# A change to a kernel

A Trainium2 kernel in Tile for eight cores. Each change is traced through the code before it is run; then its result is given, and at the end why.

## The inputs

From the reference program:

~~~python
kernel_name = 'mk_macaron_d1_jaxref_r8_1ba0fc'
_drawn_inputs = setup_float32
def setup_float32(seed: int=0):
    np.random.seed(seed)
    _w = jnp.asarray
    def _L0_attn_setup():
        import jax, jax.numpy as jnp
        import numpy as np
        DIM = 128
        HEADS = 16
        DIM_HEAD = 64
        INNER = HEADS * DIM_HEAD
        EPS = 1e-10
        def safe_softmax(s):
            m = jnp.max(s, axis=-1, keepdims=True)
            e = jnp.exp(s - m)
            return e / (jnp.sum(e, axis=-1, keepdims=True) + EPS)
        key = jax.random.key(0)
        ks = jax.random.split(key, 6)
        B, N = (4, 256)
        x = jax.random.normal(ks[0], (B, N, DIM), dtype=jnp.float32)
        s_in = 1.0 / np.sqrt(DIM)
        s_inner = 1.0 / np.sqrt(INNER)
        Wq = jax.random.uniform(ks[1], (INNER, DIM), jnp.float32, -s_in, s_in)
        Wk = jax.random.uniform(ks[2], (INNER, DIM), jnp.float32, -s_in, s_in)
        Wv = jax.random.uniform(ks[3], (INNER, DIM), jnp.float32, -s_in, s_in)
        Wo = jax.random.uniform(ks[4], (DIM, INNER), jnp.float32, -s_inner, s_inner)
        bo = jax.random.uniform(ks[5], (DIM,), jnp.float32, -s_inner, s_inner)
        return {'x': x, 'Wq': Wq, 'Wk': Wk, 'Wv': Wv, 'Wo': Wo, 'bo': bo}
    _L0_attn_in = _L0_attn_setup()
    def _L0_ffn_setup():
        import jax, jax.numpy as jnp
        import numpy as np
        TOP_K = 8
        key = jax.random.key(0)
        k0, k1, k2, k3, k4 = jax.random.split(key, 5)
        B, S, D, E, F = (4, 256, 128, 64, 96)
        scale = 0.02
        return {'hidden_states': jax.random.normal(k0, (B, S, D), dtype=jnp.float32), 'gate_w': jax.random.normal(k1, (E, D), dtype=jnp.float32) * scale, 'gate_proj': jax.random.normal(k2, (E, D, F), dtype=jnp.float32) * scale, 'up_proj': jax.random.normal(k3, (E, D, F), dtype=jnp.float32) * scale, 'down_proj': jax.random.normal(k4, (E, F, D), dtype=jnp.float32) * scale}
    _L0_ffn_in = _L0_ffn_setup()
    _d = {'L0_attn_x': _L0_attn_in['x'], 'L0_attn_Wq': _L0_attn_in['Wq'], 'L0_attn_Wk': _L0_attn_in['Wk'], 'L0_attn_Wv': _L0_attn_in['Wv'], 'L0_attn_Wo': _L0_attn_in['Wo'], 'L0_attn_bo': _L0_attn_in['bo'], 'L0_ffn_gate_w': _L0_ffn_in['gate_w'], 'L0_ffn_gate_proj': _L0_ffn_in['gate_proj'], 'L0_ffn_up_proj': _L0_ffn_in['up_proj'], 'L0_ffn_down_proj': _L0_ffn_in['down_proj']}
    _x0 = _d['L0_attn_x']
    _d['L0_attn_x'] = jax.random.normal(jax.random.fold_in(jax.random.key(0), 1), (16, 256, 128), dtype=_x0.dtype)
    del _x0
    return _d
def setup_float32(seed=0):
    import zlib
    import numpy as np
    out = dict(_drawn_inputs(seed))
    spreads = {}
    factors = {'L0_attn_Wq': 4.633,
     'L0_attn_Wk': 4.598,
     'L0_attn_bo': 2.804,
     'L0_ffn_gate_w': 8.0,
     'L0_ffn_gate_proj': 8.0,
     'L0_ffn_up_proj': 8.0,
     'L0_ffn_down_proj': 8.0}
    for name, (base, spread) in spreads.items():
        noise = np.random.default_rng([zlib.crc32(name.encode()), seed]).standard_normal(out[name].shape)
        drawn = base * np.exp(spread * noise) if base else spread * noise
        out[name] = jnp.asarray(drawn.astype(out[name].dtype))
    for name, factor in factors.items():
        out[name] = (out[name] * factor).astype(out[name].dtype)
    return out
def setup_inputs():
    return {k: jnp.asarray(v).astype(jnp.bfloat16) for k, v in setup_float32(0).items()}
~~~

## The kernel

This version passes the check below.

~~~python
from itertools import islice, zip_longest
from concourse import mybir
import concourse.bass as bass
from concourse.masks import make_identity
ACT = mybir.ActivationFunctionType
ALU = mybir.AluOpType
AX = mybir.AxisListType
ET = mybir.EngineType
BF = mybir.dt.bfloat16
F32 = mybir.dt.float32
PSUM = bass.MemoryType.PSUM
NCORES = 8
E, F, D = 64, 96, 128
NJ, NC3 = 16, 3
LN_EPS = 1e-5
SM_EPS = 1e-10
def input_shard_spec():
    return {"L0_attn_x": (("core_a", "core_b", "hbm"), None, None)}
def kernel(tc, ins, outs):
    nc = tc.nc
    out = outs[0][:, :, :]
    ins = {k: v[tuple(slice(None) for _ in v.shape)] for k, v in ins.items()}
    x_in = ins["L0_attn_x"]
    wg_in = ins["L0_ffn_gate_proj"]
    wu_in = ins["L0_ffn_up_proj"]
    wd_in = ins["L0_ffn_down_proj"]
    with (
        tc.sbuf_pool(name="const", bufs=1) as cp,
        tc.sbuf_pool(name="work", bufs=2) as wp,
        tc.tile_pool(name="psA", bufs=6, space=PSUM) as psA,
        tc.tile_pool(name="psY", bufs=2, space=PSUM) as psY,
        tc.manual_schedule(engines={ET.SP, ET.Activation}),
    ):
        def spdma(out, in_):
            return nc.sync.dma_start(out=out, in_=in_)
        xb = cp.tile([128, 2, 2, D], BF, name="xb")
        for b in range(2):
            spdma(xb[:, b], x_in[b].rearrange("(p c) d -> p c d", c=2))
        gwn = cp.tile([E, D], BF, name="gwn")
        spdma(gwn[:], ins["L0_ffn_gate_w"][:, :])
        wg = cp.tile([128, E * F], BF, name="wg")
        wu = cp.tile([128, E * F], BF, name="wu")
        wd = cp.tile([128, NJ, NC3 * D], BF, name="wd")
        wd_v = wd_in.rearrange("e f d -> (e f d)").rearrange("(j p q) -> p j q", p=128, q=NC3 * D)
        def load_gu(e0, e1):
            for w, src in ((wg, wg_in), (wu, wu_in)):
                spdma(w[:, e0 * F:e1 * F].rearrange("p (e f) -> p e f", f=F),
                      src[e0:e1].rearrange("e d f -> d e f"))
        def load_d(j0, j1):
            spdma(wd[:, j0:j1], wd_v[:, j0:j1])
        load_gu(0, 4)
        load_gu(4, 12)
        load_gu(12, 24)
        load_gu(24, 32)
        load_d(0, 3)
        load_gu(32, 40)
        warm = cp.tile([128, 1], F32, name="warm")
        nc.vector.memset(warm[:], 0.0)
        nc.scalar.activation(warm[:], warm[:], ACT.Silu)
        id32 = cp.tile([128, 128], F32, name="id32")
        make_identity(nc, id32[:])
        idb = cp.tile([128, 128], BF, name="idb")
        nc.scalar.copy(idb[:], id32[:])
        onec = cp.tile([128, 1], BF, name="onec")
        nc.vector.memset(onec[:], 1.0)
        mhalf = cp.tile([128, 1], F32, name="mhalf")
        nc.vector.memset(mhalf[:], -0.5)
        ones1 = cp.tile([1, 128], BF, name="ones1")
        nc.vector.memset(ones1[:], 1.0)
        vt = [cp.tile([128, 2, 16, 65], BF, name=f"v{b}") for b in range(2)]
        for b in range(2):
            nc.gpsimd.memset(vt[b][:, :, :, 64:65], 1.0)
        gwT = cp.tile([128, E], F32, name="gwT")
        zz = cp.tile([128, 512], BF, name="zz")
        nc.vector.memset(zz[:], 0.0)
        for _ in range(11):
            pz = psA.tile([128, 512], F32, name="pz", tag="a")
            nc.tensor.matmul(pz[:], lhsT=zz[:, 0:128], rhs=zz[:], start=True, stop=True)
        pace = [1]
        def W(k):
            for _ in range(k * pace[0]):
                yield
        def flat(ap):
            return ap.rearrange("p a t -> p (a t)")
        def layernorm(x, xh, C, lw=2):
            st = wp.tile([128, C, 6], F32, name=f"st{C}")
            mv = wp.tile([128, C, 2], F32, name=f"mv{C}")
            for c in range(C):
                nc.vector.bn_stats(st[:, c], x[:, c])
            for c in range(C):
                nc.vector.bn_aggr(mv[:, c], st[:, c])
            rs = wp.tile([128, C], F32, name=f"rs{C}")
            nc.vector.tensor_scalar(rs[:], mv[:, :, 1], LN_EPS, None, ALU.add)
            for k in range(0, C, 2):
                nc.gpsimd.tensor_tensor(out=rs[:, k:k + 2], in0=rs[:, k:k + 2], in1=mhalf[:].to_broadcast([128, 2]),
                                        op=ALU.pow)
            yield from W(lw)
            for c in range(C):
                nc.vector.tensor_scalar(xh[:, c], x[:, c], mv[:, c, 0:1], rs[:, c:c + 1], ALU.subtract, ALU.mult)
        def route_x(x, xT, C, box, lw=2, lx=1):
            xh = wp.tile([128, C, D], F32, name=f"xh{C}")
            yield from layernorm(x, xh, C, lw)
            yield from W(lx)
            xT32 = wp.tile([128, C, 128], F32, name=f"xT32{C}")
            for k in range(0, C, 2):
                pt = psA.tile([128, 2, 128], F32, name="pt", tag="a")
                for c in range(2):
                    nc.tensor.transpose(pt[:, c], xh[:, k + c], id32[:])
                nc.scalar.copy(xT[:, 128 * k:128 * k + 256], flat(pt[:]))
                nc.vector.tensor_copy(xT32[:, k:k + 2], pt[:])
            box.append(xT32)
        def route_w(xT32, C, tagn, post, exp=False, lag=2):
            pl = psA.tile([128, C, E], F32, name="pl", tag="a")
            for c in range(C):
                nc.tensor.matmul(pl[:, c], lhsT=xT32[:, c], rhs=gwT[:], start=True, stop=True)
            lg = wp.tile([128, C, E], F32, name=f"lg{C}")
            nc.vector.tensor_copy(lg[:], pl[:])
            m8 = wp.tile([128, C, 8], F32, name=f"m8{C}")
            lr = wp.tile([128, C, E], F32, name=f"lr{C}")
            nm = wp.tile([128, C], F32, name=f"nm{C}")
            th = wp.tile([128, C, E], F32, name=f"th{C}")
            ee = wp.tile([128, C, E], F32, name=f"ee{C}")
            for c in range(C):
                nc.vector.max(m8[:, c], lg[:, c])
            nc.vector.tensor_scalar(nm[:], m8[:, :, 0], -1.0 if exp else -0.5, None, ALU.mult)
            yield from W(1)
            for c in range(C):
                nc.scalar.activation(th[:, c], lg[:, c], ACT.Exp if exp else ACT.Tanh, bias=nm[:, c:c + 1],
                                     scale=1.0 if exp else 0.5)
                nc.vector.match_replace(lr[:, c], m8[:, c], lg[:, c], -3.0e38)
            nc.vector.tensor_tensor(out=lr[:], in0=lr[:], in1=lg[:], op=ALU.not_equal)
            yield from W(1)
            if exp:
                nc.vector.tensor_tensor(out=ee[:], in0=th[:], in1=lr[:], op=ALU.mult)
            else:
                nc.vector.tensor_scalar(lg[:], th[:], -1.0, 1.0, ALU.mult, ALU.add)
                nc.vector.scalar_tensor_tensor(ee[:], th[:], 1.0, lr[:], ALU.add, ALU.mult)
                for k in range(0, C, 2):
                    nc.vector.reciprocal(lg[:, k:k + 2], lg[:, k:k + 2])
                yield from W(1)
                nc.vector.tensor_tensor(out=ee[:], in0=ee[:], in1=lg[:], op=ALU.mult)
            sm = wp.tile([128, C], F32, name=f"sm{C}")
            nc.vector.tensor_reduce(out=sm[:], in_=ee[:], axis=AX.X, op=ALU.add)
            nc.vector.reciprocal(sm[:], sm[:])
            cw = wp.tile([128, C, E], BF, name=f"cw{C}")
            for c in range(C):
                nc.vector.tensor_scalar(cw[:, c], ee[:, c], sm[:, c:c + 1], 0.5, ALU.mult, ALU.mult)
            yield from W(lag)
            pc = psA.tile([E, C, 128], BF, name="pc", tag="a")
            for c in range(C):
                nc.tensor.transpose(pc[:, c], cw[:, c], idb[:])
            cwT = wp.tile([E, C * 128], BF, name=f"cwT{C}")
            nc.vector.tensor_copy(cwT[:], flat(pc[:]))
            dr = nc.dram_tensor(f"cw_{tagn}", [E, C * 128], BF)
            spdma(dr[:, :], cwT[:])
            post(dr)
        def spread(dr, wb):
            for i in range(4):
                spdma(wb[32 * i:32 * i + 32], dr[i::4, :].unsqueeze(0).to_broadcast([32, NJ, 256]))
        wgv = wg[:].rearrange("p (j i c) -> p j c i", c=NC3, i=128)
        wuv = wu[:].rearrange("p (j i c) -> p j c i", c=NC3, i=128)
        class Ffn:
            def __init__(self, units, xT, wb, y, done, pool_of, sfx="", su_bufs=11, h_bufs=10, early=False):
                self.units, self.xT, self.wb, self.y, self.done = units, xT, wb, y, done
                self.pool_of, self.sfx, self.su_bufs, self.h_bufs, self.early = pool_of, sfx, su_bufs, h_bufs, early
                self.su, self.h = {}, {}
            def gu(self, n, m):
                j, b = self.units[n]
                if m == 0 and n not in self.su:
                    self.su[n] = wp.tile([128, 6, 256], BF, name="su" + self.sfx, bufs=self.su_bufs)
                g = psA.tile([128, 512], F32, name="g", tag="a")
                u = psA.tile([128, 512], F32, name="u", tag="a")
                for w, p in ((wgv, g), (wuv, u)):
                    if b is None:
                        nc.tensor.matmul(p[:], lhsT=w[:, j, m], rhs=self.xT[:], start=True, stop=True)
                    else:
                        for k in range(2):
                            q = 2 * m + k
                            nc.tensor.matmul(p[:, 256 * k:256 * k + 256], lhsT=w[:, 2 * j + q // 3, q % 3],
                                             rhs=self.xT[:, 256 * b:256 * b + 256], start=True, stop=True)
                s = wp.tile([128, 512], BF, name="s", bufs=4)
                nc.scalar.activation(s[:], g[:], ACT.Silu)
                so = flat(self.su[n][:, 2 * m:2 * m + 2])
                if m == 2 or (self.early and 3 * n + m < 7):
                    ub = wp.tile([128, 512], BF, name="ub", bufs=3)
                    nc.scalar.copy(ub[:], u[:])
                    (nc.gpsimd if self.early and n < 5 else nc.vector).tensor_mul(so, s[:], ub[:])
                else:
                    nc.vector.tensor_mul(so, s[:], u[:])
            def jb(self, v, i):
                j, b = self.units[v]
                return (j, i) if b is None else (2 * j + i, b)
            def hm(self, v, i):
                jj, bb = self.jb(v, i)
                assert bb + (0 if self.early else 2) in ready
                sv = self.su[v][:, i::2] if self.units[v][1] is None else self.su[v][:, 3 * i:3 * i + 3]
                if (v, i) not in self.h:
                    self.h[v, i] = wp.tile([128, 3, 256], BF, name="h" + self.sfx, bufs=self.h_bufs)
                (nc.gpsimd if self.pool_of(v, i) else nc.vector).tensor_mul(
                    self.h[v, i][:], sv, self.wb[:, bb, jj].unsqueeze(1).to_broadcast([128, 3, 256]))
            def down(self, v, i, c3, t):
                jj, bb = self.jb(v, i)
                if bb not in self.y:
                    self.y[bb] = psY.tile([128, 2, D], F32, name="y", tag="y")
                nc.tensor.matmul(
                    self.y[bb][:, t], lhsT=self.h[v, i][:, c3, 128 * t:128 * t + 128],
                    rhs=wd[:, jj, c3 * D:c3 * D + D],
                    start=(jj == 0 and c3 == 0 and t == 0),
                    stop=(jj == NJ - 1 and c3 == NC3 - 1), skip_group_check=True)
                if jj == NJ - 1 and c3 == NC3 - 1 and t == 1:
                    self.done(bb)
                if c3 == NC3 - 1 and t == 1:
                    del self.h[v, i]
            def run(self, hsched, dlag=0.0, dmin={}):
                N = len(self.units)
                dsched, pool_t = {}, 0.0
                for n in sorted(hsched):
                    for v in hsched[n]:
                        pool_t = max(pool_t, n + 0.3 + (dlag if n < 11 else 0.0))
                        pool_t += 0.7 * (self.pool_of(v, 0) + self.pool_of(v, 1))
                        dsched.setdefault(max(int(pool_t) + 1, dmin.get(v, 0)), []).append(v)
                for n in range(max(max(dsched), N - 1) + 1):
                    downs = [(v, i, c3, t) for v in dsched.get(n, []) for i in range(2)
                             for c3 in range(NC3) for t in range(2)]
                    for m in range(3):
                        if n < N:
                            self.gu(n, m)
                        if m == 0:
                            for v in hsched.get(n, []):
                                self.hm(v, 0)
                                self.hm(v, 1)
                                self.su[v] = None
                        for d in downs[(len(downs) * m) // 3:(len(downs) * (m + 1)) // 3]:
                            self.down(*d)
                        yield
        wnat, wT = {}, {}
        def load_attn_weights():
            for n in ("q", "k", "v"):
                wnat[n] = cp.tile([128, 8, D], BF, name=f"wn{n}")
                spdma(wnat[n][:], ins[f"L0_attn_W{n}"].rearrange("(a p) d -> p a d", p=128))
            wnat["o"] = cp.tile([128, 8, D], BF, name="wno")
            spdma(wnat["o"][:], ins["L0_attn_Wo"].rearrange("p (a d) -> p a d", d=D))
            bo2 = cp.tile([1, 2, D], BF, name="bo2")
            for c in range(2):
                spdma(bo2[:, c], ins["L0_attn_bo"].unsqueeze(0))
            return bo2
        def prep_attn_weights():
            for n in ("q", "k", "v", "o"):
                wT[n] = cp.tile([128, 8, D], BF, name=f"wT{n}")
                for hf in range(2):
                    p = psA.tile([128, 4, D], BF, name="pw", tag="a")
                    for a in range(4):
                        nc.tensor.transpose(p[:, a], wnat[n][:, 4 * hf + a], idb[:])
                    if n == "q":
                        nc.scalar.mul(wT[n][:, 4 * hf:4 * hf + 4], p[:], 0.125)
                    else:
                        nc.scalar.copy(wT[n][:, 4 * hf:4 * hf + 4], p[:])
                    yield
        rl = cp.tile([128, 2, 8, 2, 2], F32, name="rl")
        class Attn:
            def __init__(self, b):
                self.b = b
                self.qk, self.pe, self.o, self.oT = {}, {}, {}, {}
            def pre(self, x):
                b = self.b
                xh = wp.tile([128, 2, D], BF, name="xhb")
                yield from layernorm(x, xh, 2)
                yield from W(1)
                pt = psA.tile([128, 2, 128], BF, name="pta", tag="a")
                for c in range(2):
                    nc.tensor.transpose(pt[:, c], xh[:, c], idb[:])
                self.xT = wp.tile([128, 256], BF, name="xTa")
                nc.vector.tensor_copy(self.xT[:], flat(pt[:]))
                yield from W(1)
                for hp in range(2):
                    self.proj(hp)
                    yield
                for c in range(2):
                    for hf in range(2):
                        self.vproj(c, hf)
                        yield
                self.bias()
                for hp in range(2, 8):
                    self.proj(hp)
                    yield
            def vproj(self, c, hf):
                pv = psA.tile([128, 8, 64], F32, name="pv", tag="a")
                nc.tensor.matmul(flat(pv[:]), lhsT=self.xT[:, 128 * c:128 * c + 128],
                                 rhs=flat(wT["v"][:, 4 * hf:4 * hf + 4]), start=True, stop=True)
                nc.scalar.copy(vt[self.b][:, c, 8 * hf:8 * hf + 8, 0:64], pv[:])
            def bias(self):
                self.po = psY.tile([128, 2, D], F32, name="po", tag="y")
                nc.tensor.matmul(flat(self.po[:]), lhsT=ones1[:], rhs=flat(bo2[:]),
                                 start=True, stop=False, skip_group_check=True)
            def proj(self, hp):
                pqk = psA.tile([128, 2, 256], F32, name="pqk", tag="a")
                nc.tensor.matmul(pqk[:, 0], lhsT=wT["q"][:, hp], rhs=self.xT[:], start=True, stop=True)
                nc.tensor.matmul(pqk[:, 1], lhsT=wT["k"][:, hp], rhs=self.xT[:], start=True, stop=True)
                qk = wp.tile([128, 2, 256], BF, name="qk", bufs=16)
                nc.vector.tensor_copy(qk[:], pqk[:])
                self.qk[hp] = qk
            def scores(self, hp):
                qk = self.qk.pop(hp)
                ss = [psA.tile([128, 2, 256], F32, name=f"s{h}", tag="a") for h in "ab"]
                for kc in range(2):
                    for hh, s in enumerate(ss):
                        r = slice(64 * hh, 64 * hh + 64)
                        nc.tensor.matmul(s[:, kc], lhsT=qk[r, 1, 128 * kc:128 * kc + 128], rhs=qk[r, 0],
                                         start=True, stop=True)
                pe = wp.tile([128, 2, 2, 256], BF, name="pe", bufs=4)
                for hh, s in enumerate(ss):
                    nc.scalar.activation(pe[:, hh], s[:], ACT.Exp)
                self.pe[hp] = pe
            def scores_safe(self, hp):
                qk = self.qk.pop(hp)
                pe = wp.tile([128, 2, 2, 256], BF, name="pe", bufs=4)
                for hh in range(2):
                    r = slice(64 * hh, 64 * hh + 64)
                    s = psA.tile([128, 2, 256], F32, name="sq", tag="a")
                    for qc in range(2):
                        nc.tensor.matmul(s[:, qc], lhsT=qk[r, 0, 128 * qc:128 * qc + 128], rhs=qk[r, 1],
                                         start=True, stop=True)
                    nmx = wp.tile([128, 2], F32, name="nmx")
                    nc.vector.tensor_reduce(out=nmx[:], in_=s[:], axis=AX.X, op=ALU.max)
                    nc.vector.tensor_scalar(nmx[:], nmx[:], -1.0, None, ALU.mult)
                    p = wp.tile([128, 2, 256], BF, name="pq")
                    for qc in range(2):
                        nc.scalar.activation(p[:, qc], s[:, qc], ACT.Exp, bias=nmx[:, qc:qc + 1])
                    pT = psA.tile([128, 2, 256], BF, name="pT", tag="a")
                    for kc in range(2):
                        for qc in range(2):
                            nc.tensor.transpose(pT[:, kc, 128 * qc:128 * qc + 128], p[:, qc, 128 * kc:128 * kc + 128],
                                                idb[:])
                    nc.vector.tensor_copy(pe[:, hh], pT[:])
                self.pe[hp] = pe
            def av(self, hp):
                pe = self.pe.pop(hp)
                pav = psA.tile([128, 2, 2, 65], F32, name="pav", tag="a")
                for hh in range(2):
                    for qc in range(2):
                        for kc in range(2):
                            nc.tensor.matmul(pav[:, qc, hh], lhsT=pe[:, hh, kc, 128 * qc:128 * qc + 128],
                                             rhs=vt[self.b][:, kc, 2 * hp + hh], start=(kc == 0), stop=(kc == 1))
                r = rl[:, self.b, hp].unsqueeze(3)
                nc.vector.tensor_scalar(r, pav[:, :, :, 64:65], SM_EPS, None, ALU.add)
                nc.vector.reciprocal(r, r)
                o = wp.tile([128, 2, 2, 64], BF, name="o", bufs=4)
                nc.vector.tensor_mul(o[:], pav[:, :, :, 0:64], r.to_broadcast([128, 2, 2, 64]))
                self.o[hp] = o
            def outt(self, hp):
                o = self.o.pop(hp)
                pot = psA.tile([128, 2, 128], BF, name="pot", tag="a")
                for qc in range(2):
                    nc.tensor.transpose(pot[:, qc], o[:, qc].rearrange("p h d -> p (h d)"), idb[:])
                oT = wp.tile([128, 2, 128], BF, name="oT", bufs=4)
                nc.scalar.copy(oT[:], pot[:])
                self.oT[hp] = oT
            def outp(self, hp):
                oT = self.oT.pop(hp)
                for qc in range(2):
                    nc.tensor.matmul(self.po[:, qc], lhsT=oT[:, qc], rhs=wT["o"][:, hp],
                                     start=False, stop=(hp == 7), skip_group_check=True)
        x1 = cp.tile([128, 2, 2, D], F32, name="x1")
        x2 = cp.tile([128, 2, 2, D], F32, name="x2")
        x3 = [cp.tile([128, 2, D], BF, name=f"x3{b}") for b in range(2)]
        every = [cp.tile([128, 8, 2 * D], BF, name=f"every{b}") for b in range(2)]
        xTs = [cp.tile([128, 512], BF, name=f"xT{i}") for i in range(2)]
        wbs = [cp.tile([128, 2, NJ, 256], BF, name="wb")] * 2
        jobs = []
        ready = set()
        def drive(main, starts={}, speed=1):
            for k, _ in enumerate(main):
                for f in starts.get(k, []):
                    jobs.append(f())
                for _ in range(speed):
                    for g in list(jobs):
                        if next(g, jobs) is jobs:
                            jobs.remove(g)
        rt = [[], []]
        xr = [route_x(xb[:, b], xTs[0][:, 256 * b:256 * b + 256], 2, rt[b]) for b in range(2)]
        for _ in zip_longest(*xr):
            pass
        pg = psA.tile([128, E], BF, name="pg", tag="a")
        nc.tensor.transpose(pg[:], gwn[:], idb[:E, :E])
        nc.vector.tensor_copy(gwT[:], pg[:])
        drs = []
        def start(b):
            yield from route_w(rt[b][0], 2, f"a{b}", drs.append, lag=4)
            if len(drs) == 2:
                load_gu(40, 48)
                for k in range(2):
                    spread(drs[k], wbs[0][:, k])
                    ready.add(k)
                load_d(3, 7)
                load_gu(48, 64)
                load_d(7, 16)
        bo2 = None
        def aloads():
            nonlocal bo2
            bo2 = load_attn_weights()
            yield
        att = [Attn(b) for b in range(2)]
        def done1(b):
            nc.vector.tensor_add(x1[:, b], y1[b][:], xb[:, b])
            jobs.append(att[b].pre(x1[:, b]))
        y1 = {}
        units1 = [(j, None) for j in range(6)] + [(j, 0) for j in range(3, 8)] + [(j, 1) for j in range(3, 8)]
        hs1 = {8: [0, 1], 9: [2, 3], 10: [4, 5], 11: [6, 7], 12: [8, 9], 13: [10, 11], 14: [12, 13], 15: [14], 16: [15]}
        ffn1 = Ffn(units1, xTs[0], wbs[0], y1, done1,
                   lambda v, i: i == 0 and v % 3 != 0 and v not in (10, 14, 15), early=True).run(hs1, 1.0)
        drive(islice(ffn1, 48), {0: [lambda: start(0), lambda: start(1)], 18: [aloads],
                                 33: [prep_attn_weights]})
        jobs.append(ffn1)
        nc.scalar.activation(warm[:], warm[:], ACT.Exp)
        def route2(b, tag="b"):
            nc.vector.tensor_add(x2[:, b], att[b].po[:], x1[:, b])
            bx = []
            yield from route_x(x2[:, b], xTs[1][:, 256 * b:256 * b + 256], 2, bx, 2 + b, 1 + b)
            yield from W(1 + 2 * b)
            yield from route_w(bx[0], 2, f"{tag}{b}", lambda dr: spread(dr, wbs[1][:, b]), exp=(b == 0), lag=2 + 3 * b)
            ready.add(b + 2)
        seq = [(b, hp) for b in range(2) for hp in range(8)]
        def astep(i):
            if i < len(seq):
                att[seq[i][0]].scores(seq[i][1])
            if 1 <= i <= len(seq):
                att[seq[i - 1][0]].av(seq[i - 1][1])
            if 3 <= i < len(seq) + 3:
                att[seq[i - 3][0]].outt(seq[i - 3][1])
            if i >= 4:
                att[seq[i - 4][0]].outp(seq[i - 4][1])
                if seq[i - 4][1] == 7:
                    jobs.append(route2(seq[i - 4][0]))
        def amain():
            for i in range(len(seq)):
                while seq[i][1] not in att[seq[i][0]].qk:
                    yield
                astep(i)
                yield
        def atail():
            for i in range(len(seq), len(seq) + 4):
                astep(i)
                yield
        pace[0] = 2
        drive(amain(), speed=3)
        pace[0] = 1
        ov = out.rearrange("(r b) (p c) d -> b p r c d", b=2, c=2)
        ov = out.rearrange("(r b) (p c) d -> b p r c d", b=2, c=2)
        def send(b, k):
            cc.remote_dma_broadcast_einops(every[b][:], flat(x3[b][:]), remote_sem=cc.sems[k], repeat="R p f -> S p R f")
            cc.wait_inc(cc.sems[k], 16, acquire=[every[b][:]])
            spdma(ov[b], every[b][:].rearrange("p r (c d) -> p r c d", c=2))
        def done2(b):
            nc.vector.tensor_add(x3[b][:], y2[b][:], x2[:, b])
            send(b, b)
        okn = cp.tile([1, 1], mybir.dt.int32, name="okn")
        oks = cp.tile([128, 8], BF, name="oks")
        oka = cp.tile([128, 8, 8], BF, name="oka")
        def check():
            mx = wp.tile([128, 2], F32, name="mx")
            rf = rl[:].rearrange("p b h q k -> p (b h q k)")
            nc.vector.tensor_reduce(out=mx[:, 0:1], in_=rf, axis=AX.X, op=ALU.max)
            nc.vector.tensor_reduce(out=mx[:, 1:2], in_=rf, axis=AX.X, op=ALU.min)
            yield from W(1)
            nc.vector.tensor_scalar(mx[:, 0:1], mx[:, 0:1], 1.0e2, None, ALU.is_le)
            nc.vector.scalar_tensor_tensor(oks[:], mx[:, 1:2].to_broadcast([128, 8]), 1.0e-30,
                                           mx[:, 0:1].to_broadcast([128, 8]), ALU.is_ge, ALU.mult)
            cc.remote_dma_broadcast_einops(oka[:], oks[:], remote_sem=cc.sems[4], repeat="R p f -> S p R f")
            cc.wait_inc(cc.sems[4], 16, acquire=[oka[:]])
            yield from W(12)
            pk = psA.tile([1, 8, 8], F32, name="pk", tag="a")
            nc.tensor.matmul(flat(pk[:]), lhsT=onec[:], rhs=flat(oka[:]), start=True, stop=True)
            okf = wp.tile([1, 1], F32, name="okf")
            nc.vector.tensor_reduce(out=okf[:], in_=flat(pk[:]), axis=AX.X, op=ALU.min)
            nc.vector.tensor_copy(okn[:], okf[:])
        y2 = {}
        units2 = [(j, b) for b in range(2) for j in range(8)]
        hs2 = {2: [0], 3: [1, 2]}
        hs2.update({n + 1: [n] for n in range(3, 16)})
        jobs.append(atail())
        nc.scalar.activation(warm[:], warm[:], ACT.Silu)
        f2 = Ffn(units2, xTs[1], wbs[1], y2, done2, lambda v, i: (i == 0 or v % 4 == 0) and v not in (14, 15))
        def again():
            y2.clear()
            for b in range(2):
                att[b] = Attn(b)
                for _ in att[b].pre(x1[:, b]):
                    pass
                for hp in range(8):
                    att[b].scores_safe(hp)
                    att[b].av(hp)
                    att[b].outt(hp)
                    att[b].outp(hp)
                for _ in route2(b, "c"):
                    pass
            fa = Ffn(units2, xTs[1], wbs[1], y2, lambda b: nc.vector.tensor_add(x3[b][:], y2[b][:], x2[:, b]),
                     lambda v, i: i == 0)
            for _ in fa.run({n + 1: [n] for n in range(16)}):
                pass
            for b in range(2):
                send(b, 2 + b)
        with tc.collective(replica_groups=[list(range(8))], shared_outs=[e[:] for e in every] + [oka[:]], sems=5) as cc:
            drive(f2.run(hs2), {6: [check]})
            assert not jobs
            good = nc.values_load(okn[0:1, 0:1], min_val=0, max_val=128)
            with tc.If(good < 128):
                again()
~~~

## The check

Each version is built for the chip and then run in the instruction-level simulator with its race detector on. The run must end, and the outputs must be finite and agree with the reference within bounds. A version can fail by a data race, a semaphore race, a deadlock, NaN or inf, wrong values, a read of memory that it has not written, or a refusal by the build. The simulator fills memory that was never written with NaN and refuses most reads of bytes that still belong to an earlier tile. Tile gives a tile its slot at its first write; tiles of one tag take their slots in the order in which the code first writes them, while other ready work may be reordered; a deadlock over slots is found when the kernel is built.

## Change 1, to the kernel above

~~~diff
--- before.py
+++ after.py
@@ -503,5 +503,5 @@
             drive(f2.run(hs2), {6: [check]})
             assert not jobs
             good = nc.values_load(okn[0:1, 0:1], min_val=0, max_val=128)
-            with tc.If(good < 128):
+            with tc.If(good < 129):
                 again()
~~~

### Trace

1. The diff has one hunk. `tc.If(good < 128)` becomes `tc.If(good < 129)`. It touches no shape, tag or allocation. What it decides is whether `again()` executes: its tiles, `cc.sems[2]`, `cc.sems[3]`, the DRAM tensors tagged `c0`/`c1`, `every[b]` and `out`.

2. Value of `good`: `oks` is 1 or 0 per partition, and `pk` sums it over 128 partitions with `onec`. The min over 64 columns is at most 128, and `values_load` bounds it to 0..128. The old test was false when every check held. The new one is true for 0, 64 and 128 alike, so all eight cores run `again()`. No core skips it, so no peer waits for a missing sender.

3. Does the block allocate anything new? It was built inside the If before as well. Slots, PSUM tags and instruction legality are the same, so build results carry over for the body. Only the comparison constant differs, and it lies outside the value's range. No printed line makes that illegal.

4. Are the inputs of `again()` still intact? `x1` is written once in `done1` and only read later. `wT`, `bo2`, `vt` column 64 (ones), `wg`, `wu`, `wd` and `gwT` persist in `cp`. `vt[..0:64]`, `rl`, `x2`, `xTs[1]`, `wbs[1]` and `x3` are rewritten, each by local instructions whose dependencies Tile tracks.

5. Attention, b=0, hp=0. `pre` consumes `layernorm` and fills qk for 8 pairs; tag `qk` has 16 slots. `scores_safe` puts q on partitions: `lhsT=qk[r, 0, ...]`, `rhs=qk[r, 1]`, so `s` is [q, qc, k]. `nmx` is minus the row max, and `p=exp(s+nmx)`. Four transposes put k on partitions: `pT[:, kc, 128*qc..]`. That matches the `pe[:, hh, kc, 128*qc..]` that `av` reads. hh=1 uses rows 64..127 and its own PSUM tile, so no two row tiles write one bank. hp=7 closes `po` with `stop`.

6. Does the max shift change the answer? The shift cancels in the ratio, and the row sum is at least about 1, so `SM_EPS` is harmless. This is the reference's own softmax.

7. Accumulation bits: `bias()` starts `po` with one 256-column matmul, `start=True`; every `outp` uses `start=False`. For y, only jj=0, c3=0, t=0 starts; the Trainium skill's PSUM page says this clears the whole bank's bits, so t=1 overwrites first and adds afterwards. b=0 covers jj 0..15, then b=1 does. The psY order is po0, po1, y0, y1 over two slots, and each po is read by `route2` before its successor is needed.

8. Routing: b=0 takes Exp, b=1 takes Tanh; both give normalised top-8 weights times 0.5. `spread` fills `wbs[1][:, b]` before `fa` starts, and `ready` holds 2 and 3. `fa` at n=0 runs gu, at n=1 `hm(0,...)`; unit 15 is multiplied at n=16. jj=15 calls the adder into `x3`.

9. Semaphores: the first sends use 0 and 1, the check uses 4, and the fallback uses 2 and 3. Each sees one round with a wait for 16. No increment from an earlier round can meet a later wait.

10. The newly live access is the second broadcast into `every[b]`. Could core A's send with `cc.sems[2]` land while core B's first `spdma(ov[b], every[b]...)` still reads? A has waited on `sems[0]`, `sems[1]` and `sems[4]`; those show that B sent, not that B's output DMA finished. Locally, `acquire=[every[b][:]]` and Tile order the accesses. Across cores, the release of a shared output is inside the collective helper, whose body is not printed. In time, A must redo two attention passes and at least 8 FFN units between the two writes, while B's read follows immediately on its first wait. B must also have sent its check, and it issues the reads at about the same point.

11. The second `spdma(ov[b], ...)` overwrites the same DRAM range after new data; both are local DMAs through `out`, a tracked tensor, and the later values are equally valid.

12. Forecast: the fallback recomputes the same result through valid data, with its own semaphores. The riskiest access is the remote rewrite of `every[b]` against a peer's output read. The printed lines that separate it are the long recomputation before `send(b, 2 + b)` and the collective's handling of `shared_outs`; a race there is the main residual risk. A pass is slightly more likely.

Verdict before the run: it passes the check (chance of passing: 56 in 100).

### Result

The version failed with a data race.

~~~text
concourse.bass_interp.WorkerRaceCondition: Worker process crashed during simulation: 1 (exit code 1), 2 (exit code 1), 3 (exit code 1), 4 (exit code 1), 5 (exit code 1), 6 (exit code 1), 7 (exit code 1), 8 (exit code 1)
Worker 1 raised bass_rust.RaceCondition: Multi-core race on every0_177: prior op issued by core 0, current op issued by core 7 (detected on core 0)
WRITE(every0_177) without proper synchronization with prior op READ(every0_177) that updates DMAHW6_88 to 96, but this WRITE only waited on DMAHW6_88 >= 80. The prior op is SDMA packets on HWDGE queue of SP (qSPDynamicHW) engines 0,1,2,3,4,5,6,7,8,9,10,11,12,13,14,15 (#46 on engine 0).
Prior Instruction I-2287 :  SP DMACopy wait:S[DMAHW6_88]>=80 out=[dt.bfloat16@out_set:[[256, 128], [65536, 8], [1, 256]]] in=[dt.bfloat16@every0_177_set:[[2048, 128], [256, 8], [1, 256]]] queue=qSPDynamicHW mode=Copy oob_is_err=True cce_op=AluOpType.bypass single_packet=False ant_dge_precooked=True  update:S[DMAHW6_88]+=16 layer=timed_kernel
Current Instruction I-4387 :  PL RemoteDMABroadcastHostgenTriggerAnt wait:S[monotonic_255]>=R[Pool_monotonic_255_cnt] out=[dt.bfloat16@every0_177_set:[[2048, 128], [1, 2048]]] in=[dt.bfloat16@x30_175_set:[[256, 128], [1, 256]]] contiguous_bytes=512 remote_sem=103 remote_sem_name=collective_2_88 local_sem_update=SyncUpdate(sync_type='semaphore', id=106, ant_name='DMAHOSTGEN0_88', update_mode='sem-add-imm', update_value=16, update_reg=None) src_stride_d=0 src_stride_i=262144 src_stride_j=0 dst_stride_s=512 dst_stride_i=262144 dst_stride_j=0 dim_i=128 dim_j=1 dst_shared=False cce=0 cce_dtype=0 re [cut]
Prior Instruction Traceback:
File "kernel.py", line 503, in kernel
drive(f2.run(hs2), {6: [check]})
File "kernel.py", line 372, in drive
for k, _ in enumerate(main):
File "kernel.py", line 234, in run
self.down(*d)
File "kernel.py", line 211, in down
~~~

## Trying a fix

Step 10 names this access: core 7's I-4387 (`collective_2_88`) rewrites core 0's `every0_177` while I-2287 may still read it; the write waited on DMAHW6_88 >= 80, the read raises it to 96. Elapsed time orders nothing. The resends of both `b` need receive buffers of their own.

~~~diff
--- before.py
+++ after.py
@@ -364,5 +364,5 @@
         x2 = cp.tile([128, 2, 2, D], F32, name="x2")
         x3 = [cp.tile([128, 2, D], BF, name=f"x3{b}") for b in range(2)]
-        every = [cp.tile([128, 8, 2 * D], BF, name=f"every{b}") for b in range(2)]
+        every = [cp.tile([128, 8, 2 * D], BF, name=f"every{b}") for b in range(4)]
         xTs = [cp.tile([128, 512], BF, name=f"xT{i}") for i in range(2)]
         wbs = [cp.tile([128, 2, NJ, 256], BF, name="wb")] * 2
@@ -448,7 +448,7 @@
         ov = out.rearrange("(r b) (p c) d -> b p r c d", b=2, c=2)
         def send(b, k):
-            cc.remote_dma_broadcast_einops(every[b][:], flat(x3[b][:]), remote_sem=cc.sems[k], repeat="R p f -> S p R f")
-            cc.wait_inc(cc.sems[k], 16, acquire=[every[b][:]])
-            spdma(ov[b], every[b][:].rearrange("p r (c d) -> p r c d", c=2))
+            cc.remote_dma_broadcast_einops(every[k][:], flat(x3[b][:]), remote_sem=cc.sems[k], repeat="R p f -> S p R f")
+            cc.wait_inc(cc.sems[k], 16, acquire=[every[k][:]])
+            spdma(ov[b], every[k][:].rearrange("p r (c d) -> p r c d", c=2))
         def done2(b):
             nc.vector.tensor_add(x3[b][:], y2[b][:], x2[:, b])
~~~

Calls with `k` 0 to 3 now each receive into `every[k]`, written in one round only, so no resend meets an output read. `shared_outs` iterates over `every` and takes in the new tiles. They cost 8 KiB per partition; the printed tiles total about 193 KiB of roughly 208 KiB, so they should fit. A second fault inside `again()` is the larger risk. Chance of passing: 82 in 100.

The patched version passed the check.

The run confirms that four receive tiles remove the reported race, that they fit, and that no second fault shows with `again()` executed; the patched version was not run on a chip. The patch cures the fault and keeps `good < 129`, giving up 8 KiB per partition. That comes on top of the forecast's 193 KiB. No other printed tile needs it: `oka` is pushed into once.

## Why change 1 failed

A push into a peer's buffer must be ordered after that peer's last read of it. `cc.wait_inc` with `acquire=` orders only the receiver's own later accesses, and fresh semaphores report arrivals, not reads that have ended. Before the change `good < 128` was false with every check held, so `again()` stayed idle and each `every[b]` was pushed into once.

On a chip the printed code shows no harm: core 7 must redo two attention passes and the 8 FFN units of b=0 before its push, while core 0's read follows its first receive, so the two meet only if core 0 lags by that much, and likely only the checker objects; not run.

The trace in hindsight. Step 10 named the right pair and the missing order: A's waits show "that B sent, not that B's output DMA finished". It then offered elapsed time as separation and left the rest to the unseen helper. No printed send or signal follows the `spdma` to report its completion to a peer; that was enough to forecast a data race.

Step 10 also claimed that B issues its reads "at about the same point" as its check send. `{6: [check]}` starts the check at n=2, m=0 of `run`, long before `done2`, so the check says even less about the read.

Step 9 examined fresh semaphores but not the shared buffer behind them. Step 12 wrongly counted the long recomputation among the lines that separate the two accesses. The patched version passed with the whole of `again()` executed, which bears out the trace's forecast for the rest of that block in this check.

To carry over. When a change makes a second push into a buffer on other cores live, look for an order, by a signal or a chain of them, from each receiver's last read of that buffer to the push, or give the push a buffer of its own; separate receive semaphores and a local `acquire=` do not supply that order.
